# A change to a kernel

A Trainium2 kernel in raw Bass. Each change is traced through the code before it is run; then its result is given, and at the end why.

## The inputs

From the reference program:

~~~python
kernel_name = 'mk_macaron_d2_jaxref_r8_f95d7f'
~~~

The reference program's inputs, by name, type and shape:

~~~text
L0_attn_x: float32 [32, 256, 128]
L0_attn_Wq: float32 [128, 128]
L0_attn_bq: float32 [128]
L0_attn_Wd: float32 [128, 32]
L0_attn_bd: float32 [32]
L0_attn_Wu: float32 [32, 256]
L0_attn_bu: float32 [256]
L0_attn_Wo: float32 [128, 128]
L0_attn_bo: float32 [128]
L0_ffn_weight: float32 [128, 128]
L0_ffn_aux_weight1: float32 [128, 128]
L0_ffn_aux_weight2: float32 [128, 128]
L0_ffn_bias: float32 [128]
L1_attn_Q: float32 [64, 128, 16]
L1_attn_K: float32 [64, 128, 16]
L1_attn_V: float32 [64, 128, 16]
L1_attn_W: float32 [128, 64, 16]
L1_ffn_w_freq_real: float32 [128, 128]
L1_ffn_w_freq_imag: float32 [128, 128]
L1_ffn_bias: float32 [128]
~~~

## The kernel

This version passes the check below. Parts that the changes do not touch are left out, as marked.

~~~python
import concourse.bass as bass
import numpy as np
from concourse import mybir
from contextlib import ExitStack
F32 = mybir.dt.float32
F32R = mybir.dt.float32r
BF16 = mybir.dt.bfloat16
ALU = mybir.AluOpType
ACT = mybir.ActivationFunctionType
AX = mybir.AxisListType
B, T, D = 32, 256, 128
P = 128
TILES = B * T // P
BT = T // P
G = 16
GT = TILES // G
GB = B // G
GW = GT * D
H0, R = 16, 32
E0 = D // H0
H, DQ, DV = 16, 64, 64
PAIRS = H // 2
# ... lines 23 to 27 left out
LEAD = 5
# ... lines 29 to 39 left out
def count(n):
    return n.i * n.step + n.base if isinstance(n, Count) else n
def phases(eng, plan, early={}):
# ... lines 43 to 46 left out
    last = (G - LEAD) // 2
    before = []
    for k, stages in enumerate(plan):
        for t in range(-LEAD, 2):
            if t < 0:
                turn(before, G + t)
            if (k, t) in early:
                early[k, t]()
# ... lines 55 to 59 left out
        for t in range(2 * last, G - LEAD):
            if (k, t) in early:
                early[k, t]()
            turn(stages, t)
        before = stages
    for t in range(G - LEAD, G):
        if (k, t) in early:
            early[k, t]()
# ... lines 68 to 76 left out
def has_batch(b):
    return isinstance(b, Count) or b < B
def above_0(n):
    return isinstance(n, Count) or n > 0
def build(nc, x, Wq, bq, Wd, bd, Wu, bu, Wo, bo, W1, W2, W3, ffn_bias, Q, K, V, W, w_re, w_im, fft_bias, dft, out):
    ctx = ExitStack()
    with ctx:
        def sb(name, shape, dt=F32):
            return ctx.enter_context(nc.sbuf_tensor(name, shape, dt))
        def sem(name):
            return ctx.enter_context(nc.semaphore(name))
# ... lines 88 to 110 stand in the diff
        half_neg = sb("half_neg", [P, GT]); eps_t = sb("eps_t", [P, GT])
        bst = sb("bst", [P, 2, GT, 6]); mv = sb("mv", [P, 2, GT, 2])
        veps = sb("veps", [P, 2, GT]); rstd = sb("rstd", [P, 2, GT]); minus_1 = sb("minus_1", [P, GT])
# ... lines 114 to 116 left out
        z_bst = sb("z_bst", [P, BT, 6]); z_mv = sb("z_mv", [P, BT, 2]); z_veps = sb("z_veps", [P, BT])
        z_rstd = sb("z_rstd", [P, BT]); z_xn = sb("z_xn", [P, BT * D]); z_xT = sb("z_xT", [P, T])
        xn = sb("xn", [P, 2, GW])
        xT = sb("xT", [P, 2, GW])
        th = sb("th", [P, 2, GW])
        xl_hi = sb("xl_hi", [P, 2, GW], F32R); xl_lo = sb("xl_lo", [P, 2, GW], F32R)
        eq = sb("eq", [P, GW]); rq = sb("rq", [P, GW]); ek = sb("ek", [P, GT, P])
        phq = sb("phq", [P, 2, GW]); phk = sb("phk", [P, GT, P])
        vones = sb("vones", [P, GT, P + 1])
        cbd = sb("cbd", [P, GB, P + H0])
        den = sb("den", [P, GT, H0]); zr = sb("zr", [P, GT, H0])
        y0 = sb("y0", [P, GT, P]); yT0 = sb("yT0", [P, GW])
# ... lines 129 to 132 left out
        pr = sb("pr", [P, 3, 2, 3, P])
        pT = sb("pT", [P, 2, 2, 3, P])
        vv = space[:, 0:2 * BT * H * DV].rearrange("p (r t n) -> p r t n", r=2, t=BT)
# ... lines 136 to 144 stand in the diff
        pool_step = sem("pool_step"); rstd_ready = sem("rstd_ready")
        shift_ready = sem("shift_ready"); neg_mean_ready = sem("neg_mean_ready")
        xn_ready = sem("xn_ready"); xn_act_ready = sem("xn_act_ready"); tr_done = sem("tr_done"); xT_ready = sem("xT_ready"); xllo_ready = sem("xllo_ready"); wlin_ready = sem("wlin_ready")
        mm_done = sem("mm_done"); th_ready = sem("th_ready"); x_ready = sem("x_ready")
        q_done = sem("q_done"); kv_done = sem("kv_done"); ek_ready = sem("ek_ready"); eq_ready = sem("eq_ready"); v0_ready = sem("v0_ready"); phk_ready = sem("phk_ready"); phq_ready = sem("phq_ready")
        ctx_done = sem("ctx_done"); cbd_ready = sem("cbd_ready"); nd_done = sem("nd_done")
        den_ready = sem("den_ready"); zr_ready = sem("zr_ready"); y0_ready = sem("y0_ready"); y0t_done = sem("y0t_done"); yT0_ready = sem("yT0_ready")
        qk_done = sem("qk_done"); qk_out = sem("qk_out"); qkhi_ready = sem("qkhi_ready"); qklo_ready = sem("qklo_ready")
        s_done = sem("s_done"); max_ready = sem("max_ready"); exp_ready = sem("exp_ready")
        rinv_ready = sem("rinv_ready"); pn_ready = sem("pn_ready"); pt_done = sem("pt_done")
        pTa_ready = sem("pTa_ready"); pTb_ready = sem("pTb_ready")
        pv_done = sem("pv_done"); y_ready = sem("y_ready")
        v_done = sem("v_done"); v_ready = sem("v_ready"); w_done = sem("w_done")
        xhi_ready = sem("xhi_ready"); xlo_ready = sem("xlo_ready")
        z_stats_done = sem("z_stats_done"); z_mv_ready = sem("z_mv_ready"); z_veps_ready = sem("z_veps_ready")
# ... lines 160 to 167 stand in the diff
            return x_all[:, bass.ds(count(b * (BT * D) + t * D), n * D)]
        LIN_Q, LIN_KV, LIN_C, LIN_N, LIN_O = 1, 2, 4, 5, 7
        kv = ps[:, LIN_KV:LIN_KV + 2, :].rearrange("p b (t n) -> p (b t) n", n=2 * P)
        num_den = ps[:, LIN_N:LIN_N + 2, :].rearrange("p b (t n) -> p (b t) n", n=2 * P)
        BANK_OUT = 5
        def y_turned(g):
            return LIN_O if isinstance(g, int) and g == G - 1 else 0
        BANK_QK, BANK_S, BANK_X, BANK_T, BANK_Y = 0, 1, 5, 6, 7
        FIRST_X_BANK, FIRST_V_BANKS = BANK_Y, (BANK_X, BANK_T)
        FFN1, LIN, FFN2, SPEC1 = range(4)
        SOFT = 4 * G
        ACT_TILES = {FFN1: 2, LIN: 3, FFN2: 2, SPEC1: 2}
# ... lines 180 to 182 left out
        W_STEPS = ((0, 6), (6, 12), (12, 16))
        QK_SCALES = (SCORE_SCALE, 1.0)
        @block.sync
# ... lines 186 to 199 stand in the diff
            sp.dma_start(out_weights, W).then_inc(in_w, 16)
            with sp.Fori(0, G) as i:
                g = Count(i)
                sp.wait_ge(out_ready, count(GB * g + GB))
                sp.dma_start(out[bass.ds(count(g * GB), GB)].rearrange("b (t p) d -> p (b t) d", p=P),
                             xg(g).rearrange("p (t d) -> p t d", d=D)).then_inc(out_done, 16)
            sp.wait_ge(out_done, 16 * G)
        @block.gpsimd
        def _(pool):
            nc.gpsimd.memset(ident[:], 0.0).then_inc(pool_step, 1)
            nc.gpsimd.memset(mask[:], 0.0).then_inc(pool_step, 1)
            nc.gpsimd.memset(head_mask[:], 1.0).then_inc(pool_step, 1)
# ... lines 212 to 222 stand in the diff
            nc.gpsimd.affine_select(out=hm, in_=hm, compare_op=ALU.is_ge, fill=0.0, base=0,
                                    pattern=[[0, GB], [-E0, H0], [0, E0]], channel_multiplier=1).then_inc(pool_step, 1)
            pool.wait_ge(pool_step, 4)
            nc.gpsimd.affine_select(out=hm, in_=hm, compare_op=ALU.is_ge, fill=0.0, base=E0 - 1,
                                    pattern=[[0, GB], [E0, H0], [0, E0]], channel_multiplier=-1).then_inc(pool_const, 1)
            POOL0 = 4
            def inv_std(n, j, w):
# ... lines 230 to 234 left out
                if w == GT:
                    nc.gpsimd.tensor_tensor(neg_mean[:, j, :], mv[:, j, :, 0], minus_1[:], ALU.mult).then_inc(neg_mean_ready, 1)
                nc.gpsimd.tensor_tensor(veps[:, j, 0:w], mv[:, j, 0:w, 1], eps_t[:, 0:w], ALU.add).then_inc(pool_step, 1)
                pool.wait_ge(pool_step, count(n + (POOL0 + 1)))
                nc.gpsimd.tensor_tensor(rstd[:, j, 0:w], veps[:, j, 0:w], half_neg[:, 0:w], ALU.pow).then_inc(rstd_ready, 1)
                if w == GT:
                    pool.wait_ge(rstd_ready, count(n + 1))
                    pool.wait_ge(neg_mean_ready, count(n + 1))
                    nc.gpsimd.tensor_tensor(shift[:, j, :], neg_mean[:, j, :], rstd[:, j, :], ALU.mult).then_inc(shift_ready, 1)
            def g_inv_std(phase):
                return lambda g, j: inv_std(g + phase * G, j, GT)
            phases(pool, [[(5, g_inv_std(phase))] for phase in (FFN1, LIN, FFN2, SPEC1)])
            def scale_probs(n, j, buf):
                pool.wait_ge(rinv_ready, count(n + 1))
                r = rinv[:, j, :].rearrange("p (h q) -> p h q", h=2)
                nc.gpsimd.tensor_tensor(pr[:, buf, :, 0, :], pr[:, buf, :, 0, :],
                                        r[:, :, 0:1].to_broadcast([P, 2, P]), ALU.mult)
                nc.gpsimd.tensor_tensor(pr[:, buf, :, 1:3, :].rearrange("p h b k -> p h (b k)"),
                                        pr[:, buf, :, 1:3, :].rearrange("p h b k -> p h (b k)"),
                                        r[:, :, 1:2].to_broadcast([P, 2, 2 * P]), ALU.mult).then_inc(pn_ready, 1)
            def z_inv_std(b):
                pool.wait_ge(z_mv_ready, count(b + 1))
                if above_0(b):
                    pool.wait_ge(z_xn_ready, count(BT * b))
                nc.gpsimd.tensor_tensor(z_veps[:], z_mv[:, :, 1], eps_t[:, 0:BT], ALU.add).then_inc(z_veps_ready, 1)
                pool.wait_ge(z_veps_ready, count(b + 1))
                nc.gpsimd.tensor_tensor(z_rstd[:], z_veps[:], half_neg[:, 0:BT], ALU.pow).then_inc(z_rstd_ready, 1)
            inv_std(SOFT, 0, BT)
            inv_std(SOFT + 1, 1, BT)
            def batch(b, jb, first=False, last=False):
                for p in range(PAIRS):
                    scale_probs(b * PAIRS + p, p % 2, pr_of(p))
                    if p == LN_TURN and has_batch(b + 2):
                        inv_std(b + (SOFT + 2), jb, BT)
                    if p == Z_TURN and not first:
                        z_inv_std(b - 1)
            batches(pool, batch)
            z_inv_std(B - 1)
# ... lines 273 to 311 stand in the diff
                for t in range(w):
                    last = nc.vector.bn_stats(bst[:, j, t, :], xs(t))
                last.then_inc(stats_done, 1)
# ... lines 315 to 319 left out
            def normalise(n, xs, w, j):
# ... lines 321 to 323 left out
                for t in range(w):
                    last = nc.vector.tensor_scalar(xn[:, j, t * D:(t + 1) * D], xs(t), mv[:, j, t, 0:1],
                                                   rstd[:, j, t:t + 1], ALU.subtract, ALU.mult)
                last.then_inc(xn_ready, 1)
            def g_stats(phase):
                def f(g, j):
                    if phase == FFN1 and isinstance(g, int) and g in X_LOADS:
                        dve.wait_ge(in_x[X_LOADS.index(g)], 16)
# ... lines 332 to 335 left out
            def add_tanh(k):
                def f(g, j):
                    dve.wait_ge(th_ready, count(g + (k * G + 1)))
                    nc.vector.scalar_tensor_tensor(out=xg(g), in0=th[:, j, :], scalar=0.5, in1=xg(g),
                                                   op0=ALU.mult, op1=ALU.add).then_inc(x_ready, 1)
                return f
            def add_bank(done, base, bank):
                def f(g, j):
                    dve.wait_ge(done, count(g + (base + 1)))
                    nc.vector.tensor_tensor(xg(g), ps[:, bank(j), :], xg(g), ALU.add).then_inc(x_ready, 1)
# ... lines 346 to 352 left out
            def phi_q(g, j):
# ... lines 354 to 356 left out
                nc.vector.scalar_tensor_tensor(out=phq[:, j, :], in0=eq[:], scalar=1.0, in1=rq[:],
                                               op0=ALU.min, op1=ALU.add).then_inc(phq_ready, 1)
            def x_lin_low(g, j):
                dve.wait_ge(xT_ready, count(g + (G + 1)))
                if isinstance(g, Count) or g >= 2:
# ... lines 362 to 364 left out
            def context_mask(g, j):
# ... lines 366 to 368 left out
                c = ps[:, LIN_C, :].rearrange("p (b n) -> p b n", b=GB)
                nc.vector.tensor_tensor(cbd[:, :, 0:P], c[:, :, 0:P], head_mask[:], ALU.mult)
                nc.vector.tensor_tensor(cbd[:, :, P:], head_mask[:].rearrange("p b (h e) -> p b h e", e=E0)[:, :, :, 0],
                                        c[:, :, P:P + 1].to_broadcast([P, GB, H0]), ALU.mult).then_inc(cbd_ready, 1)
            def z_and_y(g, j):
                dve.wait_ge(nd_done, count(g + 1))
                nc.vector.tensor_scalar(den[:], num_den[:, :, P:P + H0], Z_EPS, None, ALU.add).then_inc(den_ready, 1)
# ... lines 376 to 380 left out
                nc.vector.tensor_tensor(y0[:].rearrange("p t (h e) -> p t h e", e=E0),
                                        num_den[:, :, 0:P].rearrange("p t (h e) -> p t h e", e=E0),
                                        zr[:].unsqueeze(3).to_broadcast([P, GT, H0, E0]), ALU.mult).then_inc(y0_ready, 1)
            def ln_soft_stats(b, j):
                stats(b + SOFT, lambda t: xb(b, t, 1), BT, j, 4 * G if above_0(b - 1) else 3 * G + 1)
            def ln_soft_norm(b, j):
                normalise(b + SOFT, lambda t: xb(b, t, 1), BT, j)
            def x_low(b, j, bank=BANK_X):
# ... lines 389 to 391 left out
                nc.vector.tensor_tensor(x_lo[:, j, :], ps[:, bank, 0:T], x_hi[:, j, :].bitcast(F32), ALU.subtract).then_inc(xlo_ready, 1)
# ... lines 393 to 398 left out
            def mask_scores(n, j):
                if above_0(2 * n - 2):
                    dve.wait_ge(exp_ready, count(2 * n - 2))
                for h in range(2):
                    dve.wait_ge(s_done, count(2 * n + (1 + h)))
                    nc.vector.memset(pause[:, 2 * j + h:2 * j + h + 1], 0.0)
                    for qt in range(2):
                        w = (qt + 1) * P
                        o = ps[:, BANK_S + 2 * j + h, qt * P:qt * P + w]
                        last = nc.vector.tensor_tensor_reduce(o, o, mask[:, T - w:T], -1.0, -MASKED, ALU.add, ALU.min,
# ... lines 409 to 427 left out
            def add_z(b, w_after=None):
                dve.wait_ge(w_done, count(b + 1 if w_after is None else w_after))
                nc.vector.tensor_tensor(xb(b), ps[:, BANK_X, 0:BT * D], xb(b), ALU.add).then_inc(x_ready, 1)
            def add_spectral(b, w_after):
                dve.wait_ge(w_done, count(w_after))
                nc.vector.tensor_tensor(xb(b), ps[:, BANK_X, BT * D:], xb(b), ALU.add).then_inc(out_ready, 1)
            def z_stats(b):
                dve.wait_ge(x_ready, count(b + (SOFT + 1)))
                nc.vector.memset(pause[:, 6:7], 0.0)
                for t in range(BT):
# ... lines 438 to 441 left out
                for t in range(BT):
                    last = nc.vector.bn_aggr(z_mv[:, t, :], z_bst[:, t, :])
                last.then_inc(z_mv_ready, 1)
            def z_norm(b, t):
# ... lines 446 to 449 left out
                nc.vector.tensor_scalar(z_xn[:, t * D:(t + 1) * D], xb(b, t, 1), z_mv[:, t, 0:1],
                                        z_rstd[:, t:t + 1], ALU.subtract, ALU.mult).then_inc(z_xn_ready, 1)
            def qk_weights_low(s):
                dve.wait_ge(su_hi, 2 * s + 2)
                at = slice(s * H * DQ, (s + 1) * H * DQ)
                nc.vector.scalar_tensor_tensor(out=wqk_lo[:, s, :], in0=qk_weights[:, at], scalar=QK_SCALES[s],
                                               in1=wqk_hi[:, s, :].bitcast(F32), op0=ALU.mult, op1=ALU.subtract).then_inc(su_lo, 1)
            def v_weights_low():
# ... lines 458 to 461 left out
                ln_soft_stats(1, 1)
            phases(dve, [[(3, g_norm(FFN1)), (5, g_stats(FFN1)), (0, add_tanh(0))],
                         [(1, context_mask), (1, phi_q), (4, g_norm(LIN)), (5, g_stats(LIN)), (3, x_lin_low), (2, phi_k), (1, z_and_y),
# ... lines 465 to 472 stand in the diff
            qk_low(1, 1)
            mask_scores(0, 0)
# ... lines 475 to 516 left out
            z_stats(B - 1)
            z_norm(B - 1, 0)
            z_norm(B - 1, 1)
# ... lines 520 to 528 stand in the diff
            act.wait_ge(su_pe, 2)
            nc.scalar.copy(wc[:], ps[:, 3, 0:D]).then_inc(su_ev, 1)
            def small_out():
                act.wait_ge(su_pe, 3)
                nc.scalar.copy(abT[:, 0, :], ps[:, 3, 0:D])
                nc.scalar.mul(abT[:, 1, :], ps[:, 3, D:2 * D], -1.0).then_inc(su_ev, 1)
                act.wait_ge(su_pe, 4)
                nc.scalar.copy(wkv_hi[:], ps[:, 4, 0:2 * D])
                nc.scalar.copy(wq_hi[:], wq_s[:])
                nc.scalar.mul(circ[:], ps[:, 2, D:2 * D], 0.5 / D).then_inc(su_ev, 1)
            def qk_weights_high(s):
                act.wait_ge(in_qk, 32)
                for i in range(2):
                    at = slice(512 * i, 512 * i + 512)
                    nc.scalar.mul(wqk_hi[:, s, at], qk_weights[:, 1024 * s + 512 * i:1024 * s + 512 * i + 512], QK_SCALES[s]).then_inc(su_hi, 1)
            def v_weights_high():
                act.wait_ge(in_v, 16)
                for i in range(2):
                    at = slice(512 * i, 512 * i + 512)
                    nc.scalar.copy(v_hi[:, at], v_weights[:, at]).then_inc(su_hi, 1)
            def w_out():
                act.wait_ge(in_w, 16)
# ... lines 551 to 556 stand in the diff
                    act.wait_ge(shift_ready, count(n + 1))
                    if above_0(n - 1):
                        act.wait_ge(tr_done, count(n - 1))
                    nc.scalar.copy(act_pause[:, j:j + 1], shift[:, j, 0:1])
                    for t in range(GT - ACT_TILES[phase], GT):
                        last = nc.scalar.activation(xn[:, j, t * D:(t + 1) * D], xg(g, t, 1), ACT.Identity,
                                                    bias=shift[:, j, t:t + 1], scale=rstd[:, j, t:t + 1])
                    last.then_inc(xn_act_ready, 1)
                return f
            def xT_out(phase):
                def f(g, j):
                    act.wait_ge(tr_done, count(g + (phase * G + 1)))
                    if phase == LIN and (isinstance(g, Count) or g >= 2):
# ... lines 570 to 579 left out
            def tanh(phase, k):
                def f(g, j):
                    act.wait_ge(mm_done, count(g + (phase * G + 1)))
                    if above_0(g + (phase * G - 1)):
                        act.wait_ge(x_ready, count(g + (phase * G - 1)))
                    nc.scalar.activation(th[:, j, :], ps[:, BANK_OUT + j, :], ACT.Tanh).then_inc(th_ready, 1)
                return f
            def exp_k(g, j):
# ... lines 588 to 590 left out
                nc.scalar.activation(ek[:], kv[:, :, 0:P], ACT.Exp, bias=-1.0).then_inc(ek_ready, 1)
# ... lines 592 to 595 left out
            def exp_q(g, j):
# ... lines 597 to 599 left out
                nc.scalar.activation(eq[:], ps[:, LIN_Q, :], ACT.Exp, bias=bq_col[:])
                nc.scalar.activation(rq[:], ps[:, LIN_Q, :], ACT.Relu, bias=bq_col[:]).then_inc(eq_ready, 1)
# ... lines 602 to 604 left out
                nc.scalar.copy(yT0[:], ps[:, y_turned(g), :]).then_inc(yT0_ready, 1)
            phases(act, [[(2, xT_out(FFN1)), (3, act_norm(FFN1)), (1, tanh(FFN1, 0))],
# ... lines 607 to 613 stand in the diff
                if above_0(2 * PAIRS * (b - 1)):
                    act.wait_ge(s_done, count(2 * PAIRS * (b - 1)))
                nc.scalar.copy(x_hi[:, j, :], ps[:, bank, 0:T]).then_inc(xhi_ready, 1)
# ... lines 617 to 633 left out
            def exp_head(n, j, h, buf):
# ... lines 635 to 641 left out
                for qt in range(2):
                    w = (qt + 1) * P
                    at = 2 * h + qt
                    dst = pr[:, buf, h, 0, :] if qt == 0 else pr[:, buf, h, 1:3, :].rearrange("p b k -> p (b k)")
                    last = nc.scalar.activation(dst, ps[:, BANK_S + 2 * j + h, qt * P:qt * P + w], ACT.Exp,
                                                bias=neg_max[:, j, at:at + 1], scale=-1.0, accum_out=rsum[:, j, at:at + 1])
# ... lines 648 to 653 left out
            def values_out(b, j, c, bank=BANK_X):
# ... lines 655 to 658 left out
                nc.scalar.copy(vv[:, j, c % 2, 512 * (c // 2):512 * (c // 2) + 512], ps[:, bank, :]).then_inc(v_ready, 1)
            def y_out(b, jb, p, first=False):
# ... lines 661 to 663 left out
                at = jb * PAIRS + p - 1
                if at > 0:
                    nc.scalar.copy(y_ring[:, (at - 1) * T:(at + 1) * T], ps[:, BANK_Y, :]).then_inc(y_ready, 1)
# ... lines 667 to 718 left out
            probs_T(B * PAIRS - 1, 1)
            last_y_out()
            z_xT_out(B - 1, B + 1)
# ... lines 722 to 729 stand in the diff
            mm(ps[:, 3, 0:D], w123_s[:, 0, :], w23[:], start=True, stop=True).then_inc(su_pe, 1)
            pe.wait_ge(su_ev, 2)
            def small_products():
                pe.wait_ge(in_small, 16 * SMALL_LOADS)
                cos, sin, nsin = (dft_s[:, k, :] for k in range(3))
                mm(ps[:, 3, 0:D], wre_s[:], cos, start=True, stop=False, skip_group_check=True)
                mm(ps[:, 3, 0:D], wim_s[:], sin, start=False, stop=True, skip_group_check=True)
# ... lines 737 to 748 stand in the diff
                    pe.wait_ge(xn_ready, count(g + (phase * G + 1)))
                    pe.wait_ge(xn_act_ready, count(n + 1))
                    if phase == LIN and above_0(g):
                        pe.wait_ge(xllo_ready, count(g))
                        if above_0(g - 2):
                            pe.wait_ge(yT0_ready, count(g - 2))
                    elif phase == FFN2 and isinstance(g, int) and g == 0:
                        pe.wait_ge(xllo_ready, G)
                        pe.wait_ge(yT0_ready, G - 1)
                    elif phase == LIN or isinstance(g, int) and g == 0:
                        if above_0(n):
                            pe.wait_ge(xT_ready, count(n))
                    elif above_0(n - 1):
                        pe.wait_ge(xT_ready, count(n - 1))
                    if phase == FFN2 and isinstance(g, int) and g == 1:
                        pe.wait_ge(eq_ready, G)
                    for t in range(GT):
# ... lines 766 to 773 stand in the diff
                    if phase == FFN1 and isinstance(g, int) and g == 0:
                        pe.wait_ge(bias_ready, 1)
                    if phase == FFN2 and isinstance(g, int) and g == 0:
                        pe.wait_ge(y0_ready, G)
# ... lines 778 to 785 stand in the diff
                    last.then_inc(mm_done, 1)
                return f
            def keys_values(g, j):
# ... lines 789 to 792 left out
                if isinstance(g, int) and g == 0:
                    pe.wait_ge(su_ev, 4)
                    pe.wait_ge(wlin_ready, 1)
# ... lines 796 to 803 stand in the diff
                        mm(o, xl_hi[:, j, at], wkv_lo[:], start=False, stop=False, skip_group_check=True)
                        last = mm(o, xl_lo[:, j, at], wkv_hi[:], start=False, stop=True, skip_group_check=True)
                last.then_inc(kv_done, 1)
            def queries(g, j):
# ... lines 808 to 810 left out
                mm(o, wq_hi[:], xl_hi[:, j, :], start=True, stop=False, skip_group_check=True)
                mm(o, wq_hi[:], xl_lo[:, j, :], start=False, stop=False, skip_group_check=True)
                mm(o, wq_lo[:], xl_hi[:, j, :], start=False, stop=True, skip_group_check=True).then_inc(q_done, 1)
            def lin_context(g, j):
# ... lines 815 to 817 left out
                for b in range(GB):
                    for t in range(BT):
                        last = mm(ps[:, LIN_C, b * 2 * P:b * 2 * P + P + 1], phk[:, b * BT + t, :], vones[:, b * BT + t, :],
                                  start=(t == 0), stop=(t == BT - 1))
                last.then_inc(ctx_done, 1)
            def lin_outputs(g, j):
                pe.wait_ge(cbd_ready, count(g + 1))
                pe.wait_ge(phq_ready, count(g + 1))
                if isinstance(g, int) and g == 0:
# ... lines 827 to 829 left out
                for t in range(GT):
                    last = mm(num_den[:, t, 0:P + H0], phq[:, j, t * P:(t + 1) * P], cbd[:, t // BT, :],
                              start=True, stop=True, skip_group_check=True)
                last.then_inc(nd_done, 1)
            def y0_transpose(g, j):
                pe.wait_ge(y0_ready, count(g + 1))
                if y_turned(g) == LIN_O:
                    pe.wait_ge(x_ready, count(g + G))
                else:
                    pe.wait_ge(xllo_ready, count(g + 3) if isinstance(g, Count) else min(g + 3, G))
                for t in range(GT):
                    last = tr(ps[:, y_turned(g), t * P:(t + 1) * P], y0[:, t, :], ident[:])
                last.then_inc(y0t_done, 1)
# ... lines 843 to 850 stand in the diff
                last.then_inc(mm_done, 1)
            phases(pe, [[(2, transpose(FFN1)), (1, product(FFN1, wc[:], FFN_B, th_ready, 0))],
# ... lines 853 to 860 stand in the diff
                    last = tr(ps[:, bank, t * P:(t + 1) * P], xn[:, j, t * D:(t + 1) * D], ident[:])
                last.then_inc(tr_done, 1)
            def qk_product(n, p, jb, j):
                of_pair = slice(p * 2 * DQ, (p + 1) * 2 * DQ)
                for s in range(2):
                    o = ps[:, BANK_QK, s * T:(s + 1) * T]
                    mm(o, wqk_hi[:, s, of_pair], x_hi[:, jb, :], start=True, stop=False, skip_group_check=True)
                    mm(o, wqk_hi[:, s, of_pair], x_lo[:, jb, :], start=False, stop=False, skip_group_check=True)
                    last = mm(o, wqk_lo[:, s, of_pair], x_hi[:, jb, :], start=False, stop=True, skip_group_check=True)
                last.then_inc(qk_done, 1)
            def scores(n, jb, j):
# ... lines 872 to 874 left out
                for h in range(2):
                    of_head = slice(h * DQ, (h + 1) * DQ)
                    q, key = (qk_raw[of_head, 0:P], qk_raw[of_head, T:T + P]) if j == 0 else (qk_odd[of_head, 0, :], qk_odd[of_head, 1, :])
                    mm(ps[:, BANK_S + 2 * j + h, 0:P], q, key, start=True, stop=True, skip_group_check=True)
                for k, (q, key) in enumerate(((qk_hi, qk_hi), (qk_hi, qk_lo), (qk_lo, qk_hi))):
                    for h in range(2):
                        of_head = slice(h * DQ, (h + 1) * DQ)
                        last = mm(ps[:, BANK_S + 2 * j + h, P:P + T], q[of_head, j, 0:P], key[of_head, j, P:],
                                  start=(k == 0), stop=(k == 2), skip_group_check=True)
                        if k == 2:
                            last.then_inc(s_done, 1)
            def probs_transpose(n, j, buf, y_calls):
# ... lines 887 to 889 left out
                for k in range(6):
# ... lines 891 to 894 left out
                    last = tr(to, pr[:, buf, k // 3, k % 3, :], ident[:])
                last.then_inc(pt_done, 1)
            def values(b, j, c, bank=BANK_X):
                at = slice(512 * (c // 2), 512 * (c // 2) + 512)
                tok = slice((c % 2) * P, (c % 2 + 1) * P)
                mm(ps[:, bank, :], x_hi[:, j, tok], v_hi[:, at], start=True, stop=False, skip_group_check=True)
                mm(ps[:, bank, :], x_hi[:, j, tok], v_lo[:, at], start=False, stop=False, skip_group_check=True)
                mm(ps[:, bank, :], x_lo[:, j, tok], v_hi[:, at], start=False, stop=True, skip_group_check=True).then_inc(v_done, 1)
            def products(n, p, jb, j, half):
                pe.wait_ge(pTa_ready, count(n + 1))
                pe.wait_ge(pTb_ready, count(n + 1))
                for kt in range(BT):
                    for k in range(2):
                        h = 2 * p + k
                        last = mm(ps[k * DV:(k + 1) * DV, BANK_Y, half * T + kt * P:(half + 1) * T], vv[:, jb, kt, h * DV:(h + 1) * DV],
                                  pT[:, j, k, 0:2, :] if kt == 0 else pT[:, j, k, 2, :], start=(kt == 0), stop=(kt == 1),
                                  skip_group_check=True)
                last.then_inc(pv_done, 1)
            def project_out(b, j, steps, only=False):
                pe.wait_ge(y_ready, count(PAIRS // 2 * (b + 1) + 1))
                for k in range(*steps):
                    t, p = k // PAIRS, k % PAIRS
                    last = mm(ps[:, BANK_X, t * D:(t + 1) * D], yT[:, j, p, t * P:(t + 1) * P], wz[:, p, :],
                              start=(p == 0), stop=(p == PAIRS - 1), skip_group_check=True)
                if (only or not above_0(b)) and steps[1] == BT * PAIRS:
                    last.then_inc(w_done, 1)
            def spectral_transpose(b):
                pe.wait_ge(z_xn_ready, count(BT * b + BT))
                for t in range(BT):
                    last = tr(ps[:, BANK_X, T + t * P:T + (t + 1) * P], z_xn[:, t * D:(t + 1) * D], ident[:])
# ... lines 925 to 932 stand in the diff
                last.then_inc(w_done, 1)
            x_transpose(0, 0, FIRST_X_BANK)
            pe.wait_ge(su_lo, 3)
# ... lines 936 to 938 left out
            pe.wait_ge(x_ready, 4 * G - 1)
            values(0, 0, 0)
            pe.wait_ge(x_ready, 4 * G)
# ... lines 942 to 946 left out
            def batch(b, jb, first=False, last=False):
                for p in range(PAIRS):
# ... lines 949 to 973 left out
                    if p == V_TURN and not last:
                        pe.wait_ge(xlo_ready, count(b + 2))
                        if not first:
                            pe.wait_ge(x_ready, count(b + SOFT))
# ... lines 978 to 1003 left out
            project_out(B - 1, 1, (0, BT * PAIRS), only=True)
# ... lines 1005 to 1007 left out
_INS = ["L0_attn_x", "L0_attn_Wq", "L0_attn_bq", "L0_attn_Wd", "L0_attn_bd", "L0_attn_Wu", "L0_attn_bu",
        "L0_attn_Wo", "L0_attn_bo", "L0_ffn_weight", "L0_ffn_aux_weight1", "L0_ffn_aux_weight2", "L0_ffn_bias",
        "L1_attn_Q", "L1_attn_K", "L1_attn_V", "L1_attn_W", "L1_ffn_w_freq_real", "L1_ffn_w_freq_imag", "L1_ffn_bias"]
def dft_tables():
    a = 2 * np.pi / D * (np.arange(D)[:, None] * np.arange(D)[None, :] % D)
    return np.concatenate([np.cos(a), np.sin(a), -np.sin(a)], axis=1).astype(np.float32)
def laid_out(name, a):
    a = np.asarray(a)
    if name in ("L0_ffn_weight", "L0_ffn_aux_weight1", "L0_attn_Wd"):
# ... lines 1017 to 1022 stand in the diff
def kernel(**inputs):
    import concourse.bacc as bacc
    from concourse.bass_utils import run_bass_kernel_spmd
    nc = bacc.Bacc("TRN2", target_bir_lowering=False, num_devices=1)
    arrays, args = {}, []
    for name in _INS:
        a = np.ascontiguousarray(laid_out(name, inputs[name]))
        arrays[name] = a
        args.append(nc.dram_tensor(name, a.shape, mybir.dt.from_np(a.dtype), kind="ExternalInput").ap())
    arrays["dft"] = dft_tables()
    args.append(nc.dram_tensor("dft", (D, 3 * D), F32, kind="ExternalInput").ap())
# ... lines 1034 to 1037 left out
~~~

## The check

Each version is built for the chip and then run in the instruction-level simulator with its race detector on. The run must end, and the outputs must be finite and agree with the reference within bounds. A version can fail by a data race, a semaphore race, a deadlock, NaN or inf, wrong values, a read of memory that it has not written, or a refusal by the build. The simulator fills memory that was never written with NaN and refuses most reads of bytes that still belong to an earlier tile. The race detector takes semaphore waits and drains, with what follows from them, as order. Queue order serves between TensorE's matmuls and transposes, except in the row-tile case below; on another engine it does not order a compute instruction's write after an earlier compute instruction's read, whatever the distance. It also counts as data races, when nothing orders them, two engines on one PSUM bank and 32-partition quadrant, reads included; two matmuls from different row tiles of one tiling mode into one bank and quadrant; and two Pool instructions in which different Q7 cores both read or both write the same 16 partitions, the cores being counted from each operand's start partition. A wait on an engine's compute instruction covers its earlier compute instructions. Most reads of SBUF or PSUM bytes last written under another tensor's name are refused, padding included.

## Change 1, to the kernel above

~~~diff
--- before.py
+++ after.py
@@ -88,23 +88,22 @@
         x_all = sb("x_all", [P, TILES * D])
         ident = sb("ident", [P, P])
         mask = sb("mask", [P, T])
-        ones_bf = sb("ones_bf", [P, 512], BF16)
+        row_of = sb("row_of", [P, 4, P], BF16); row_col = sb("row_col", [P, 4])
         head_mask = sb("head_mask", [P, GB, P])
         wq_s = sb("wq_s", [P, D]); wdT_s = sb("wdT_s", [R, D]); wu_s = sb("wu_s", [R, 2 * D])
-        bd_s = sb("bd_s", [R, 1]); wo_s = sb("wo_s", [P, D])
+        bd_s = sb("bd_s", [R, 8]); wo_s = sb("wo_s", [P, D])
         w123_s = sb("w123_s", [P, 3, D]); wre_s = sb("wre_s", [P, D]); wim_s = sb("wim_s", [P, D])
         dft_s = sb("dft_s", [P, 3, D])
-        rows = sb("rows", [1, 5 * D])
-        FFN_B, FFT_B, BO_B, KV_B = 0, D, 2 * D, 3 * D
+        ffn_row = sb("ffn_row", [1, D]); rows = sb("rows", [4, D]); row_scale = sb("row_scale", [4, 1])
+        FFN_B, FFT_B, BO_B, K_B, V_B = (0, 0), (0, 1), (1, 1), (2, 1), (3, 1)
         space = sb("space", [P, 2 * BT * H * DV + 2 * PAIRS * T])
         qk_weights, v_weights, out_weights = space[:, 0:2 * H * DQ], space[:, 2 * H * DQ:3 * H * DQ], space[:, 3 * H * DQ:4 * H * DQ]
         w23 = sb("w23", [P, D]); wc = sb("wc", [P, D])
         wkv_hi = sb("wkv_hi", [P, 2 * D], F32R); wkv_lo = sb("wkv_lo", [P, 2 * D], F32R)
         wq_hi = sb("wq_hi", [P, D], F32R); wq_lo = sb("wq_lo", [P, D], F32R); bq_col = sb("bq_col", [P, 1])
         abT = sb("abT", [P, 2, D]); circ = sb("circ", [P, D])
-        bias_bf = sb("bias_bf", [P, 5 * D], BF16)
-        kvrow = sb("kvrow", [1, 2 * D])
-        rest = sb("rest", [1, 2, 3 * D])
+        bias_bf = sb("bias_bf", [P, 2, D], BF16)
+        rest = sb("rest", [4, 2, D])
         wqk_hi = sb("wqk_hi", [P, 2, H * DQ], F32R); wqk_lo = sb("wqk_lo", [P, 2, H * DQ], F32R)
         v_hi = sb("v_hi", [P, H * DV], F32R); v_lo = sb("v_lo", [P, H * DV], F32R)
         wz = sb("wz", [P, PAIRS, D])
@@ -136,9 +135,9 @@
         y_ring = space[:, 2 * BT * H * DV:]
         yT = y_ring.rearrange("p (r a t) -> p r a t", r=2, a=PAIRS)
         ps = ctx.enter_context(nc.psum_tensor("ps", [P, 8, 512], F32))
-        in_x = [sem(f"in_x{k}") for k in range(3)]; in_ffn = sem("in_ffn")
-        in_small = sem("in_small"); in_bias = sem("in_bias"); in_qk = sem("in_qk"); in_v = sem("in_v"); in_w = sem("in_w")
-        pool_const = sem("pool_const");
+        in_x = [sem(f"in_x{k}") for k in range(5)]; in_ffn = sem("in_ffn")
+        in_small = sem("in_small"); in_bias = sem("in_bias"); in_ffn_bias = sem("in_ffn_bias"); in_wo = sem("in_wo"); in_qk = sem("in_qk"); in_v = sem("in_v"); in_w = sem("in_w")
+        pool_const = sem("pool_const"); row_step = sem("row_step")
         su_pe = sem("su_pe"); su_ev = sem("su_ev"); su_row = sem("su_row"); bias_ready = sem("bias_ready")
         su_hi = sem("su_hi"); su_lo = sem("su_lo")
         stats_done = sem("stats_done"); mv_ready = sem("mv_ready")
@@ -160,8 +159,8 @@
         z_rstd_ready = sem("z_rstd_ready"); z_xn_ready = sem("z_xn_ready"); z_tr_done = sem("z_tr_done")
         z_xT_ready = sem("z_xT_ready"); out_ready = sem("out_ready"); out_done = sem("out_done")
         block = ctx.enter_context(nc.Block())
-        FFN_LOADS, SMALL_LOADS, BIAS_LOADS = 3, 9, 4
-        X_LOADS = (0, 2, 5, G)
+        FFN_LOADS, SMALL_LOADS, BIAS_LOADS = 3, 8, 3
+        X_LOADS = (0, 1, 2, 3, 5, G)
         def xg(g, t=0, n=GT):
             return x_all[:, bass.ds(count(g * GW + t * D), n * D)]
         def xb(b, t=0, n=BT):
@@ -186,14 +185,16 @@
         def _(sp):
             def tiles_of(a, b0, b1):
                 return a[b0:b1].rearrange("b (t p) d -> p (b t) d", p=P)
-            for k, w in enumerate((W1, W2, W3)):
-                sp.dma_start(w123_s[:, k, :], w).then_inc(in_ffn, 16)
-            for loaded, g0, g1 in zip(in_x, X_LOADS, X_LOADS[1:]):
-                if g0 == X_LOADS[2]:
-                    for dst, src in ((bd_s[:], bd.unsqueeze(1)), (wdT_s[:], Wd), (wu_s[:], Wu), (wq_s[:], Wq), (wo_s[:], Wo),
-                                     (wre_s[:], w_re), (wim_s[:], w_im), (dft_s[:].rearrange("p a d -> p (a d)"), dft)):
+            for k, (loaded, g0, g1) in enumerate(zip(in_x, X_LOADS, X_LOADS[1:])):
+                sp.dma_start(x_all[:, g0 * GW:g1 * GW].rearrange("p (t d) -> p t d", d=D), tiles_of(x, g0 * GB, g1 * GB)).then_inc(loaded, 16)
+                if k == 0:
+                    for w, src in ((1, W2), (2, W3), (0, W1)):
+                        sp.dma_start(w123_s[:, w, :], src).then_inc(in_ffn, 16)
+                if k == 1:
+                    for dst, src in ((bd_s[:], bd), (wdT_s[:], Wd), (wu_s[:], Wu), (wre_s[:], w_re), (wim_s[:], w_im),
+                                     (dft_s[:].rearrange("p a d -> p (a d)"), dft), (wq_s[:], Wq)):
                         sp.dma_start(dst, src).then_inc(in_small, 16)
-                sp.dma_start(x_all[:, g0 * GW:g1 * GW].rearrange("p (t d) -> p t d", d=D), tiles_of(x, g0 * GB, g1 * GB)).then_inc(loaded, 16)
+            sp.dma_start(wo_s[:], Wo).then_inc(in_wo, 16)
             sp.dma_start(qk_weights[:, 0:H * DQ], Q).then_inc(in_qk, 16)
             sp.dma_start(qk_weights[:, H * DQ:], K).then_inc(in_qk, 16)
             sp.dma_start(v_weights, V).then_inc(in_v, 16)
@@ -212,11 +213,16 @@
             nc.gpsimd.memset(half_neg[:], -0.5)
             nc.gpsimd.memset(eps_t[:], EPS)
             nc.gpsimd.memset(minus_1[:], -1.0)
-            nc.gpsimd.memset(ones_bf[:], 1.0)
             nc.gpsimd.memset(vones[:], 1.0)
             pool.wait_ge(pool_step, 3)
             nc.gpsimd.affine_select(out=ident[:], in_=ident[:], compare_op=ALU.not_equal, fill=1.0, base=0,
                                     pattern=[[-1, P]], channel_multiplier=1).then_inc(pool_const, 1)
+            pool.wait_ge(pool_const, 1)
+            nc.gpsimd.tensor_tensor(row_col[:], ident[:, 0:4], ident[:, 32:36], ALU.add).then_inc(row_step, 1)
+            pool.wait_ge(row_step, 1)
+            nc.gpsimd.tensor_tensor(row_col[:], row_col[:], ident[:, 64:68], ALU.add).then_inc(row_step, 1)
+            pool.wait_ge(row_step, 2)
+            nc.gpsimd.tensor_copy(row_of[:], row_col[:].unsqueeze(2).to_broadcast([P, 4, P])).then_inc(pool_const, 1)
             nc.gpsimd.affine_select(out=mask[:], in_=mask[:], compare_op=ALU.is_ge, fill=MASKED, base=P,
                                     pattern=[[-1, T]], channel_multiplier=1).then_inc(pool_const, 1)
             hm = head_mask[:].rearrange("p a (h e) -> p (a h) e", e=E0)
@@ -273,39 +279,36 @@
         @block.vector
         def _(dve):
             nc.vector.memset(bias_bf[:], 0.0)
-            nc.vector.memset(kvrow[:], 0.0)
             steps = [0]
             def rowstep(ins):
                 steps[0] += 1
                 ins.then_inc(su_row, 1)
                 dve.wait_ge(su_row, count(steps[0]))
-            def split(cur, at, n):
+            def split(cur, n, at):
                 for part in range(3):
-                    piece = bias_bf[32 * part:32 * part + 1, at:at + n]
+                    piece = bias_bf[32 * part:32 * part + n, at, :]
                     rowstep(nc.vector.tensor_copy(piece, cur))
                     if part < 2:
-                        nxt = rest[:, part, 0:n]
+                        nxt = rest[0:n, part, :]
                         rowstep(nc.vector.tensor_copy(nxt, piece))
                         rowstep(nc.vector.tensor_tensor(nxt, cur, nxt, ALU.subtract))
                         cur = nxt
-            def bias_parts():
-                dve.wait_ge(in_bias, 16 * BIAS_LOADS)
-                rowstep(nc.vector.tensor_scalar(rows[:, FFT_B:FFT_B + D], rows[:, FFT_B:FFT_B + D], 0.5, None, ALU.mult))
-                split(rows[:, 0:3 * D], 0, 3 * D)
-                nc.vector.memset(kvrow[:, 0:1], 0.0).then_inc(bias_ready, 1)
-            def bias_of_keys_values():
+            def ffn_bias_parts():
+                dve.wait_ge(in_ffn_bias, 16)
+                split(ffn_row[:], 1, 0)
+                nc.vector.memset(rest[:, 0, 0:1], 0.0).then_inc(bias_ready, 1)
+            def other_biases():
                 dve.wait_ge(su_ev, 4)
                 nc.vector.tensor_tensor(wkv_lo[:], ps[:, 4, 0:2 * D], wkv_hi[:].bitcast(F32), ALU.subtract)
                 nc.vector.tensor_tensor(wq_lo[:], wq_s[:], wq_hi[:].bitcast(F32), ALU.subtract).then_inc(wlin_ready, 1)
-                dve.wait_ge(su_pe, 4)
-                bu_kv = rows[0:1, KV_B:KV_B + 2 * D].rearrange("p (h s e) -> p s h e", s=2, e=E0)
-                for s in range(2):
-                    rowstep(nc.vector.tensor_tensor(kvrow[:, s * D:(s + 1) * D].rearrange("p (h e) -> p h e", e=E0),
-                                                    ps[0:1, 7, s * D:(s + 1) * D].rearrange("p (h e) -> p h e", e=E0),
-                                                    bu_kv[:, s], ALU.add))
-                rowstep(nc.vector.tensor_scalar(kvrow[:, 0:D], kvrow[:, 0:D], 1.0, None, ALU.add))
-                split(kvrow[:], KV_B, 2 * D)
+                dve.wait_ge(in_bias, 16 * BIAS_LOADS)
+                dve.wait_ge(pool_const, 1)
+                rowstep(nc.vector.tensor_scalar(row_scale[:], ident[0:4, 0:1], -0.5, 1.0, ALU.mult, ALU.add))
+                rowstep(nc.vector.tensor_scalar(rows[:], rows[:], row_scale[:], ident[0:4, 2:3], ALU.mult, ALU.add))
+                rowstep(nc.vector.tensor_tensor(rows[:], ps[0:4, 7, 0:D], rows[:], ALU.add))
+                split(rows[:], 4, 1)
                 nc.vector.memset(rest[:, 0, 0:1], 0.0).then_inc(bias_ready, 1)
+            ffn_bias_parts()
             def stats(n, xs, w, j, x_at):
                 if above_0(x_at):
                     dve.wait_ge(x_ready, count(x_at))
@@ -465,8 +468,7 @@
                           (0, add_bank(mm_done, G, lambda j: LIN_O))],
                          [(3, g_norm(FFN2)), (5, g_stats(FFN2)), (0, add_tanh(1))],
                          [(3, g_norm(SPEC1)), (5, g_stats(SPEC1)), (0, add_bank(mm_done, 3 * G, lambda j: BANK_OUT + j))]],
-                   early={(0, -2): bias_parts, (0, 1): bias_of_keys_values,
-                          (1, 1): lambda: qk_weights_low(0), (1, G - LEAD - 1): lambda: qk_weights_low(1), (2, -LEAD): v_weights_low,
+                   early={(0, 1): other_biases, (1, 1): lambda: qk_weights_low(0), (1, G - LEAD - 1): lambda: qk_weights_low(1), (2, -LEAD): v_weights_low,
                           (3, G - 3): lambda: ln_soft_stats(0, 0), (3, G - 2): first_norm, (3, G - 1): lambda: ln_soft_norm(1, 1)})
             x_low(0, 0, FIRST_X_BANK)
             qk_low(0, 0)
@@ -520,9 +522,9 @@
             add_spectral(B - 1, B + 2)
         @block.scalar
         def _(act):
-            for done, dst, src in ((in_bias, rows[:, FFN_B:FFN_B + D], ffn_bias.unsqueeze(0)), (in_small, bq_col[:], bq.unsqueeze(1)),
-                                   (in_bias, rows[:, FFT_B:FFT_B + D], fft_bias.unsqueeze(0)),
-                                   (in_bias, rows[:, BO_B:BO_B + D], bo.unsqueeze(0)), (in_bias, rows[:, KV_B:KV_B + 2 * D], bu.unsqueeze(0))):
+            for done, dst, src in ((in_ffn_bias, ffn_row[:], ffn_bias.unsqueeze(0)), (in_small, bq_col[:], bq.unsqueeze(1)),
+                                   (in_bias, rows[0:1, :], fft_bias.unsqueeze(0)), (in_bias, rows[1:2, :], bo.unsqueeze(0)),
+                                   (in_bias, rows[2:4, :], bu)):
                 act.dma_start(dst, src).then_inc(done, 16)
             act.wait_ge(su_pe, 1)
             nc.scalar.copy(w23[:], ps[:, 2, 0:D]).then_inc(su_ev, 1)
@@ -551,6 +553,7 @@
                 for i in range(2):
                     nc.scalar.mul(wz[:, 4 * i:4 * i + 4, :].rearrange("p h d -> p (h d)"), out_weights[:, 512 * i:512 * i + 512],
                                   OUT_SCALE).then_inc(su_ev, 1)
+            small_out()
             def act_norm(phase):
                 def f(g, j):
                     n = g + phase * G
@@ -607,7 +610,7 @@
                          [(0, y0T_out), (4, act_norm(LIN)), (2, exp_k), (3, xT_out(LIN)), (2, values_lin), (2, exp_q)],
                          [(2, xT_out(FFN2)), (3, act_norm(FFN2)), (1, tanh(FFN2, 1))],
                          [(2, xT_out(SPEC1)), (3, act_norm(SPEC1))]],
-                   early={(0, 0): small_out, (1, 0): lambda: qk_weights_high(0), (1, 1): lambda: qk_weights_high(1),
+                   early={(1, 0): lambda: qk_weights_high(0), (1, 1): lambda: qk_weights_high(1),
                           (1, G - LEAD - 1): v_weights_high, (2, -LEAD): w_out})
             def x_high(b, j, bank=BANK_X):
                 act.wait_ge(tr_done, count(b + (SOFT + 1)))
@@ -722,8 +725,10 @@
         @block.tensor
         def _(pe):
             mm, tr = nc.tensor.matmul, nc.tensor.transpose
-            wu_kv = wu_s[:].rearrange("r (h s e) -> r s h e", s=2, e=E0)
-            pe.wait_ge(pool_const, 3)
+            def bias_rows(o, bias):
+                row, at = bias
+                mm(o, row_of[:, row, :], bias_bf[:, at, :].unsqueeze(1).to_broadcast([P, o.shape[1], D]), start=True, stop=False,
+                   skip_group_check=True)
             pe.wait_ge(in_ffn, 16 * FFN_LOADS)
             mm(ps[:, 2, 0:D], w123_s[:, 1, :], w123_s[:, 2, :], start=True, stop=True).then_inc(su_pe, 1)
             pe.wait_ge(su_ev, 1)
@@ -737,12 +742,14 @@
                 mm(ps[:, 3, D:2 * D], wim_s[:], cos, start=True, stop=False, skip_group_check=True)
                 mm(ps[:, 3, D:2 * D], wre_s[:], nsin, start=False, stop=True, skip_group_check=True).then_inc(su_pe, 1)
                 pe.wait_ge(su_ev, 3)
+                mm(ps[:, 4, 0:2 * D], wdT_s[:], wu_s[:], start=True, stop=True)
                 for s in range(2):
-                    mm(ps[:, 4, s * D:(s + 1) * D], wdT_s[:], wu_kv[:, s], start=True, stop=True)
-                for s in range(2):
-                    mm(ps[0:1, 7, s * D:(s + 1) * D], bd_s[:], wu_kv[:, s], start=True, stop=True)
+                    mm(ps[0:4, 7, 0:D], bd_s[:, 4 * s:4 * s + 4], wu_s[:, s * D:(s + 1) * D], start=(s == 0), stop=(s == 1),
+                       skip_group_check=True)
                 mm(ps[:, 2, D:2 * D], abT[:, 0, :], cos, start=True, stop=False, skip_group_check=True)
                 mm(ps[:, 2, D:2 * D], abT[:, 1, :], sin, start=False, stop=True, skip_group_check=True).then_inc(su_pe, 1)
+            small_products()
+            pe.wait_ge(pool_const, 4)
             def transpose(phase):
                 def f(g, j):
                     n = g + phase * G
@@ -766,8 +773,6 @@
                         last = tr(ps[:, 0 if phase == LIN else j, t * P:(t + 1) * P], xn[:, j, t * D:(t + 1) * D], ident[:])
                     last.then_inc(tr_done, 1)
                 return f
-            def bias_rows(at, n):
-                return bias_bf[:, at:at + n].unsqueeze(1).to_broadcast([P, 512 // n, n])
             def product(phase, w, bias, freed, before):
                 def f(g, j):
                     pe.wait_ge(xT_ready, count(g + (phase * G + 1)))
@@ -778,8 +783,7 @@
                     if above_0(g + (before - 1)):
                         pe.wait_ge(freed, count(g + (before - 1)))
                     bank = ps[:, BANK_OUT + j, :]
-                    mm(bank.rearrange("p (t d) -> p t d", d=D), ones_bf[:, 0:P], bias_rows(bias, D), start=True, stop=False,
-                       skip_group_check=True)
+                    bias_rows(bank.rearrange("p (t d) -> p t d", d=D), bias)
                     for t in range(GT):
                         last = mm(bank[:, t * D:(t + 1) * D], xT[:, j, t * P:(t + 1) * P], w, start=False, stop=True,
                                   skip_group_check=True)
@@ -796,8 +800,8 @@
                     pe.wait_ge(bias_ready, 2)
                 for k in range(2):
                     bank = ps[:, LIN_KV + k, :]
-                    mm(bank.rearrange("p (t d) -> p t d", d=2 * D), ones_bf[:, 0:P], bias_rows(KV_B, 2 * D), start=True, stop=False,
-                       skip_group_check=True)
+                    for s, bias in enumerate((K_B, V_B)):
+                        bias_rows(bank.rearrange("p (t s d) -> p t s d", s=2, d=D)[:, :, s, :], bias)
                     for t in range(2):
                         at, o = slice((2 * k + t) * P, (2 * k + t + 1) * P), bank[:, t * 2 * D:(t + 1) * 2 * D]
                         mm(o, xl_hi[:, j, at], wkv_hi[:], start=False, stop=False, skip_group_check=True)
@@ -843,8 +847,9 @@
             def lin_project_out(g, j):
                 pe.wait_ge(yT0_ready, count(g + 1))
                 pe.wait_ge(x_ready, count(g + G))
-                mm(ps[:, LIN_O, :].rearrange("p (t d) -> p t d", d=D), ones_bf[:, 0:P], bias_rows(BO_B, D), start=True, stop=False,
-                   skip_group_check=True)
+                if isinstance(g, int) and g == 0:
+                    pe.wait_ge(in_wo, 16)
+                bias_rows(ps[:, LIN_O, :].rearrange("p (t d) -> p t d", d=D), BO_B)
                 for t in range(GT):
                     last = mm(ps[:, LIN_O, t * D:(t + 1) * D], yT0[:, t * P:(t + 1) * P], wo_s[:], start=False, stop=True,
                               skip_group_check=True)
@@ -853,8 +858,7 @@
                         [(2, keys_values), (3, transpose(LIN)), (0, lin_project_out), (1, lin_outputs), (2, queries), (2, lin_context),
                          (1, y0_transpose)],
                         [(2, transpose(FFN2)), (1, product(FFN2, wc[:], FFN_B, th_ready, G))],
-                        [(2, transpose(SPEC1)), (1, product(SPEC1, circ[:], FFT_B, x_ready, 3 * G))]],
-                   early={(0, 0): small_products})
+                        [(2, transpose(SPEC1)), (1, product(SPEC1, circ[:], FFT_B, x_ready, 3 * G))]])
             def x_transpose(b, j, bank=BANK_X):
                 pe.wait_ge(xn_ready, count(b + (SOFT + 1)))
                 for t in range(BT):
@@ -925,8 +929,7 @@
                 last.then_inc(z_tr_done, 1)
             def spectral_product(b):
                 o = ps[:, BANK_X, BT * D:]
-                mm(o.rearrange("p (t d) -> p t d", d=D), ones_bf[:, 0:P],
-                   bias_bf[:, FFT_B:FFT_B + D].unsqueeze(1).to_broadcast([P, BT, D]), start=True, stop=False, skip_group_check=True)
+                bias_rows(o.rearrange("p (t d) -> p t d", d=D), FFT_B)
                 for t in range(BT):
                     last = mm(o[:, t * D:(t + 1) * D], z_xT[:, t * P:(t + 1) * P], circ[:], start=False, stop=True,
                               skip_group_check=True)
@@ -1017,6 +1020,13 @@
         return a.T
     if name in ("L1_attn_Q", "L1_attn_K", "L1_attn_V"):
         return a.transpose(1, 2, 0).reshape(D, -1)
+    if name == "L0_attn_bd":
+        both = np.zeros((R, 2, 4), a.dtype)
+        both[:, 0, 2] = both[:, 1, 3] = a
+        return both.reshape(R, 8)
+    if name in ("L0_attn_Wu", "L0_attn_bu"):
+        a = a.reshape(-1, H0, 2, E0).transpose(0, 2, 1, 3)
+        return a.reshape(R, 2 * D) if name == "L0_attn_Wu" else a.reshape(2, D)
     if name == "L1_attn_W":
         return a.transpose(2, 1, 0).reshape(PAIRS, P, D).transpose(1, 0, 2).reshape(P, PAIRS * D)
     return a
~~~

### Trace

1. The diff, in order.
 - Buffers: `ones_bf` becomes `row_of` [P,4,P] bf16 plus `row_col`. `bd_s` becomes [R,8]. `rows` becomes [4,D], with separate `ffn_row` and `row_scale`. `bias_bf` becomes [P,2,D] and `rest` [4,2,D]. `kvrow` goes.
 - Semaphores: five `in_x`, and new `in_ffn_bias`, `in_wo`, `row_step`. `SMALL_LOADS` is 8, `BIAS_LOADS` 3, `X_LOADS` (0,1,2,3,5,G).
 - SP: x group 0 first, FFN weights next, small loads after group 1, Wo last.
 - Pool: builds `row_of`; `pool_const` gains one increment.
 - DVE: `ffn_bias_parts` before the phases, `other_biases` at (0,1).
 - ACT: new bias loads; `small_out` before the phases.
 - PE: `small_products` before the phases, then a wait for `pool_const` 4. Banks 4 and 7 get new products. `bias_rows` now issues the bias matmul; `keys_values` calls it twice per bank. Wo is waited at g=0.
 - Host: bd, Wu and bu are laid out differently.

2. Do the load counts meet their waits? `in_small` gets seven SP loads (bd, Wd, Wu, w_re, w_im, dft, Wq) and bq from ACT: 8, or 128. `in_bias` gets fft, bo and bu: 48. `in_ffn` gets three: 48. `in_ffn_bias` gets 16, and `in_wo` gets 16 before the first use of `wo_s`. All match.

3. Is each x piece waited for? `stats` has offset 5. Turns -5 to 1 are Python integers and give g=0..6, so 0, 1, 2, 3 and 5 each find their `in_x` entry. Group 4 came with 3, and groups 6 to 15 with 5. The counted trips start at g=7. Closed.

4. Is `row_of` right and ordered? Pool waits for `pool_const` 1, adds ident columns 0:4 and 32:36, waits for `row_step` 1, adds 64:68, and waits for `row_step` 2 before the copy. `row_col[p,r]` is 1 for p=r, 32+r and 64+r. Every operand starts at partition 0, so each core keeps its own 16 partitions. `pool_const` then counts ident 1, `row_of` 2, mask 3, head mask 4. PE waits for 4 before its first transpose or bias row. DVE waits for 1 before reading `ident`; Pool itself held later increments behind that one.

5. Can the start deadlock? PE: `su_pe` 1, waits `su_ev` 1; `su_pe` 2, waits `su_ev` 2; `small_products` gives `su_pe` 3, waits `su_ev` 3, gives 4. ACT answers each in turn in `small_out`, now also before its phases. DVE needs only a DMA for `ffn_bias_parts`, and `su_ev` 4 comes without DVE. No cycle.

6. Is the bias arithmetic right? `row_scale` is 1-0.5=0.5 for row 0, and 1 elsewhere. `ident[0:4, 2:3]` adds 1 to row 2, the K row. The host puts bd in column 2 of half 0 and column 3 of half 1. The first product into `ps[0:4, 7, 0:D]` has start true and fills row 2; the second has start false and adds row 3. Rows 0 and 1 receive zero. Wu and bu are reordered as (s, h, e), which matches the old strided view. `split(rows[:], 4, 1)` writes partitions 0:4, 32:36 and 64:68, the ones `row_of` selects. Shapes and start partitions are legal.

7. Do banks clash in setup? DVE reads banks 4 and 7 after `su_ev` 4, which implies `su_pe` 4. `keys_values` waits for `su_ev` 4, `wlin_ready` and `bias_ready` 2 before reusing banks 2 and 3. Bank 7 is next written in LIN, behind DVE's `x_ready`. Closed.

8. Is `memset(bias_bf[:], 0.0)` ordered before the first split copy? Formerly the `rowstep` on `rows` came between, and its wait covered the memset. Now `dve.wait_ge(in_ffn_bias, 16)` waits on a DMA alone, and `tensor_copy(piece, cur)` writes `bias_bf[0:1, 0, :]` directly behind the memset on DVE. This is a write after a write with no semaphore. The check names write after read as unserved by queue order; for write after write it names nothing. A race is possible here, not established.

9. Does splitting the KV bias in two keep the sums? In `keys_values`, bank 2 (k=0): `bias_rows(..., K_B)` issues a matmul with `start=True` over columns 0:128 and 256:384. Then `bias_rows(..., V_B)` issues another `start=True` over 128:256 and 384:512 of the same bank and the same four quadrants. The Trainium skill's PSUM page says that a first matmul clears the written-bits of the whole 2 KiB bank in the quadrants it writes, not only of its own columns. After the V matmul, K's data stand but their bits are clear; only V columns have bits set.

10. What follows for t=0? `mm(o, xl_hi[:, j, at], wkv_hi[:], start=False, ...)` covers columns 0:256. Columns 0:128 have clear bits, so it overwrites them: the K bias row is gone. Columns 128:256 add onto the V bias. The next two matmuls accumulate normally on both. t=1 does the same at 256:384. Bank 3 and every g from 0 to 15 behave alike. The old code issued one bias matmul for the whole bank, so all bits stayed set.

11. How large is the loss? The lost row holds bd·Wu_k + bu_k + 1. `exp_k` applies `bias=-1.0` to columns 0:P, so it computes exp(k-1) in place of exp(k). A common factor would cancel in num/den, but the linear branch (its lines are left out) loses its 1 too, and the per-channel bias is lost. The feature map changes shape. All stays finite: `den` adds `Z_EPS` to positive sums.

12. Other double starts: bank 7 uses start true then false. `product`, `lin_project_out` and `spectral_product` each issue one bias matmul. `spectral_product` clears bits over BANK_X as before; its footprint and flag are unchanged.

13. Weighing: the lost K bias occurs on every schedule in all sixteen groups and yields finite wrong keys. The unguarded memset before the first split is a lesser, uncertain race. The forecast is wrong values from `keys_values`; the main doubt is whether the bound is tight enough to show them, or whether the step 8 write is reported first.

Verdict before the run: it gives wrong values (chance of passing: 12 in 100).

### Result

The version failed with a data race.

~~~text
RaceCondition: Single-core race (core 0)
WRITE(bias_bf) without proper synchronization with prior op WRITE(bias_bf) which is DVE instruction #1, but this WRITE is only synchronized with DVE instructions through #0.
Prior Instruction I-868 : DVE Memset out=[dt.uint32@bias_bf_set:[[128, 128], [1, 128]]] mode=Const constant=0 
Current Instruction I-870 : DVE TensorCopy wait:S[in_ffn_bias]>=16 out=[dt.bfloat16@bias_bf_set:[[256, 1], [1, 128]]] in=[dt.float32@ffn_row_set:[[128, 1], [1, 128]]]  update:S[su_row]++1
~~~

## Trying a fix

Step 8 found it: DVE instruction #1 is the `bias_bf` memset, while the first `tensor_copy` of `split` is synchronized only through #0. Its `in_ffn_bias` wait orders a DMA. The memset needs its own `su_row` step. Steps 9 and 10 hold too: the second `start=True` in `keys_values` is mended here.

~~~diff
--- before.py
+++ after.py
@@ -279,5 +279,4 @@
         @block.vector
         def _(dve):
-            nc.vector.memset(bias_bf[:], 0.0)
             steps = [0]
             def rowstep(ins):
@@ -295,4 +294,5 @@
                         cur = nxt
             def ffn_bias_parts():
+                rowstep(nc.vector.memset(bias_bf[:], 0.0))
                 dve.wait_ge(in_ffn_bias, 16)
                 split(ffn_row[:], 1, 0)
@@ -726,7 +726,7 @@
         def _(pe):
             mm, tr = nc.tensor.matmul, nc.tensor.transpose
-            def bias_rows(o, bias):
+            def bias_rows(o, bias, start=True):
                 row, at = bias
-                mm(o, row_of[:, row, :], bias_bf[:, at, :].unsqueeze(1).to_broadcast([P, o.shape[1], D]), start=True, stop=False,
+                mm(o, row_of[:, row, :], bias_bf[:, at, :].unsqueeze(1).to_broadcast([P, o.shape[1], D]), start=start, stop=False,
                    skip_group_check=True)
             pe.wait_ge(in_ffn, 16 * FFN_LOADS)
@@ -802,5 +802,5 @@
                     bank = ps[:, LIN_KV + k, :]
                     for s, bias in enumerate((K_B, V_B)):
-                        bias_rows(bank.rearrange("p (t s d) -> p t s d", s=2, d=D)[:, :, s, :], bias)
+                        bias_rows(bank.rearrange("p (t s d) -> p t s d", s=2, d=D)[:, :, s, :], bias, start=(s == 0))
                     for t in range(2):
                         at, o = slice((2 * k + t) * P, (2 * k + t + 1) * P), bank[:, t * 2 * D:(t + 1) * 2 * D]
~~~

The memset now raises `su_row` to 1 and DVE waits for it before the first copy; later steps count on from there. In each key-value bank, the K bias matmul alone clears the bits. The V one finds its columns clear and overwrites them, so all columns accumulate afterwards. No buffer or semaphore is added. The remaining risk is a second race that the first hid, or a `su_row` use in left-out lines. Chance of passing: 84 in 100.

The patched version passed the check.

The run confirms that the reported race is gone and that nothing else now fails; the patched version was not run on a chip. The `rowstep` around the memset cures the race and gives up only the memset's overlap with later DVE work. The hunk that gives the V bias matmul `start=False` follows the PSUM rule, but the pass does not prove that it was needed. No part of the change is given up.

## Why change 1 failed

The deciding rule comes from the check's text and the message: semaphore waits and drains count as order, queue order is granted to TensorE instructions, and the message shows that it did not order this DVE write directly behind the memset. In the kernel before the change, `bias_parts` ran a `rowstep` on the `FFT_B` part of `rows` first, and its wait covered the memset.

Chip harm is unclear. The Trainium skill's VectorE page measures stale same-engine reads after writes, which is a different case from two overlapping writes, and the DMA wait probably leaves the memset ample time.

The trace in hindsight. Step 8 found the exact pair but left it as "possible here, not established". The check's text takes waits and drains as order and grants queue order to TensorE instructions; it grants none to two overlapping DVE writes, so this pair, adjacent but for a DMA wait, was the likely report. It also precedes every LIN product, so it should have ranked first in step 13.

Steps 9 to 11 were ranked as certain wrong values, but no printed run bears that out. The first version stopped at the race, and the patched version changed the V call's flag together with the memset. By the Trainium skill's PSUM page, the K bias row would be lost on a trn2 chip with both calls at `start=True`, so the mend is sound. Whether the check would have reported wrong values for it is not settled by these two runs.

Two slips did not affect the outcome. Step 1 puts the Wo load last, but Q, K, V and W are loaded after it. Step 5 places all of ACT's answers in `small_out`, but the copies into `w23` and `wc` ahead of it give `su_ev` 1 and 2.

To carry over. When a change removes or moves a semaphore-stepped instruction on VectorE, check which earlier unsignalled writes its wait covered. A wait on a DMA semaphore does not cover an earlier overlapping VectorE write, unless that DMA was itself ordered after the write.
